# A change to a kernel

A Trainium2 kernel in Tile. Each change is traced through the code before it is run; then its result is given, and at the end why.

## The inputs

From the reference program:

~~~python
kernel_name = 'mk_prb_d1_jaxref_r8_84e0dd'
~~~

The reference program's inputs, by name, type and shape:

~~~text
L0_attn_x: float32 [4, 512, 256]
L0_attn_Wq: float32 [256, 256]
L0_attn_Wk: float32 [64, 256]
L0_attn_Wv: float32 [64, 256]
L0_attn_Wp: float32 [256, 256]
L0_ffn_gate_w: float32 [16, 256]
L0_ffn_w_gate_up: float32 [16, 256, 352]
L0_ffn_w_down: float32 [16, 176, 256]
L0_ffn_shared_gate_up: float32 [256, 704]
L0_ffn_shared_down: float32 [352, 256]
~~~

## The kernel

This version passes the check below. Parts that the changes do not touch are left out, as marked.

~~~python
import heapq
from contextlib import ExitStack
import numpy as np
import concourse.bass as bass
import concourse.tile as tile
from concourse import mybir
from concourse._compat import with_exitstack
from concourse.bass_types import dram_disjoint_views
from concourse.masks import make_identity
F32 = mybir.dt.float32
I32 = mybir.dt.int32
BF16 = mybir.dt.bfloat16
AF = mybir.ActivationFunctionType
ALU = mybir.AluOpType
AX = mybir.AxisListType
P = 128
B, T, H = 4, 512, 256
NT = T // P
NTT = B * NT
NH = H // P
G, C, D = 4, 4, 16
SLOT = 32
HEADS = G * C + G
NQK = HEADS * D
NV = G * D
E, TOPK, I, IR = 16, 2, 176, 64
IM = I - IR
SI = 2 * I
SK = -(-SI // P)
SM = SI // P * P
SR = (SI - SM) * 2 // 3
SQ = SI - SM - SR
NPROJ = NQK + NV + SLOT
WE = NH * SI + 2 * H
R, Q = P // 2, P // 4
NHALF = B * T * TOPK // R
NB = NHALF // 2 + E * Q // P
EPS = 1e-5
MASKED = -1e30
WHOLE = 1.5 * 2**23
class Plan:
    ENGINES = ("PE", "DVE", "ACT", "POOL", "SP")
    LATENCY = {"PE": 0.2, "DVE": 0.12, "ACT": 0.19, "POOL": 0.12, "SP": 0.1}
    SPAN, DENSE, WAKE = 3.4, 1.25, 0.06
    CHANGE = {
        "": 0.17, "rows32": 0.21, "cols64": 0.16, "cols32": 0.14, "rows64": 0.16, "rows64_cols32": 0.14
    }
    TURN, LAST = 0.85, 1000.0
    def __init__(self, rooms):
        self.ops = {}
        self.rooms = {pool: list(range(n)) for pool, n in rooms.items()}
        self.at = {}
    def op(
        self, key, engine, cost, run, after=(), takes=(), gives=(), wait=0.0, dense=0.0, form="",
    ):
        assert key not in self.ops, key
        self.ops[key] = dict(
            key=key, engine=engine, cost=cost, run=run, after=sorted(set(after), key=str),
            takes=list(takes), gives=list(gives), wait=wait, dense=dense, form=form,
        )
    def starts(self, turns, users):
        ops, after_turn, start = self.ops, {}, {}
# ... lines 63 to 80 left out
    def order(self, turns):
        ops = self.ops
# ... lines 83 to 100 left out
        fast, window, dense_in, form = False, 0, 0.0, ""
        def fits(o):
            need = {}
            for pool, *_ in o["takes"]:
                need[pool] = need.get(pool, 0) + 1
            return all(len(free[pool]) >= c for pool, c in need.items())
        while events:
            now = events[0][0]
            while events and events[0][0] <= now + 1e-9:
# ... lines 110 to 112 left out
                elif kind == "free":
                    free[k[0]][self.at[k]] = now
            while now >= (window + 1) * self.SPAN:
                fast = dense_in >= self.DENSE
                dense_in, window = 0.0, window + 1
            for e in self.ENGINES:
                if idle_at[e] > now + 1e-9:
                    continue
                if e == "PE":
                    line = [k for k in turns[turn : turn + 1] if k in ready[e]]
                else:
                    line = sorted(ready[e], key=start.get)
                k = next((k for k in line if fits(ops[k])), None)
# ... lines 126 to 129 left out
                for pool in {name[0] for name in o["takes"]}:
                    names = [name for name in o["takes"] if name[0] == pool]
                    oldest = sorted(free[pool], key=free[pool].get)[: len(names)]
                    for name, i in zip(names, reversed(oldest)):
                        del free[pool][i]
                        self.at[name] = i
                cost = o["cost"] * (2.0 if e == "PE" and not fast else 1.0)
                if e == "PE":
                    if o["form"] != form:
# ... lines 139 to 150 left out
                for u in users.get(k, ()):
                    left[u] -= 1
                    at = end if ops[u]["engine"] == e and not o["wait"] else seen
                    seen_at[u] = max(seen_at[u], at)
                    if left[u] == 0:
                        n += 1
# ... lines 157 to 164 left out
def turns_of(text):
    keys = (word.split(".") for word in text.split())
    return [(name, *map(int, numbers)) for name, *numbers in keys]
TURNS = turns_of("""
# ... lines 169 to 197 left out
):
    nc = tc.nc
    const = ctx.enter_context(tc.tile_pool(name="const", bufs=1))
    dram = ctx.enter_context(tc.tile_pool(name="dram", bufs=1, space=bass.MemoryType.DRAM))
    psum = ctx.enter_context(tc.tile_pool(name="psum", bufs=1, space=bass.MemoryType.PSUM))
    def sbuf(name, shape, dtype=F32):
        return const.tile([P, *shape], dtype, name=name)
    banks = [psum.tile([P, T], F32, name=f"bank_{i}") for i in range(8)]
# ... lines 206 to 209 left out
        yt=(4, [TOPK, H]),
    )
    bufs = {k: [sbuf(f"{k}_{i}", s) for i in range(n)] for k, (n, s) in shapes.items()}
    plan = Plan({"bank": 8} | {k: n for k, (n, _) in shapes.items()})
    def bank(*name):
        return banks[plan.at["bank", *name]]
    def buf(pool, *name):
        return bufs[pool][plan.at[(pool, *name)]]
    xn = [sbuf(f"xn_{b}", [NT, H]) for b in range(B)]
    xnT = sbuf("xnT", [NH, B * T])
    w_in_sb = sbuf("w_in_sb", [NH, NPROJ])
    cos_sb, sin_sb = sbuf("cos_sb", [NT, D]), sbuf("sin_sb", [NT, D])
    w_sh_sb = sbuf("w_sh_sb", [NH, 2 * SI])
    w_sd_sb = sbuf("w_sd_sb", [SK, H])
    w_p_sb = sbuf("w_p_sb", [NH, H])
    x_d = dram.tile([NB + B * T, H], F32, name="x_d")
    y_d = dram.tile([NB + TOPK * B * T, H], F32, name="y_d")
    y_of = dram_disjoint_views(y_d, NB)
    ident, not_after, ones = sbuf("ident", [P]), sbuf("not_after", [P], BF16), sbuf("ones", [P], BF16)
    mask = sbuf("mask", [T])
    minus_half = sbuf("minus_half", [NT])
    passing = sbuf("passing", [2 * HEADS * D])
    junks = [sbuf("junk", [T]), passing[:, :T]]
    junk, turns_of_junk = junks[0], iter(range(B * NT * G * C))
    straight = passing[:, : HEADS * D].rearrange("p (h d) -> p h d", d=D)
    crossed = passing[:, HEADS * D :].rearrange("p (h d) -> p h d", d=D)
    picks = bufs["yt"][0].rearrange("p k (t e) -> p k t e", e=E)
    going_on = bufs["yt"][1][:, 0, :]
    work = bufs["yt"][1][:, 1, :].rearrange("p (t e) -> p t e", e=E)
    others = bufs["yt"][2][:, 0, :].rearrange("p (t e) -> p t e", e=E)
    both, until = (bufs["xr"][m].bitcast(BF16)[:, : NTT * E] for m in range(2))
    going_on = going_on.bitcast(BF16)[:, : NTT * E]
    turned_logits = [bufs["ys"][b][:, :P] for b in range(B)]
    tops, places_of = sbuf("tops", [TOPK, NTT]), sbuf("places_of", [TOPK, NTT])
    exps, end = sbuf("exps", [NTT, E + 1]), sbuf("end", [2, E])
    share = sbuf("share", [TOPK, NTT])
    row_of, block_of = sbuf("row_of", [TOPK, NTT], BF16), sbuf("block_of", [TOPK, NTT], BF16)
    behind_halves, owner = sbuf("behind_halves", [1]), sbuf("owner", [1], I32)
    goal, token = sbuf("goal", [NB], I32), sbuf("token", [NB], I32)
    counts, small = {}, {"loaded": sbuf("loaded", [NT])}
    def shared_in(cols):
        nc.sync.dma_start(
            out=w_sh_sb[:, :, cols], in_=w_sh.rearrange("(c p) n -> p c n", p=P)[:, :, cols]
        )
    def setup():
        nc.gpsimd.memset(minus_half, -0.5)
        nc.scalar.activation(small["loaded"], minus_half, AF.Silu)
        nc.vector.memset(junk, 1.0)
        for t in range(NT):
            queue = (nc.sync, nc.scalar)[t % 2]
            queue.dma_start(out=xn[0][:, t, :], in_=x[0, t * P : (t + 1) * P])
        nc.sync.dma_start(out=xn[1], in_=x[1].rearrange("(t p) h -> p t h", p=P))
        nc.scalar.dma_start(out=w_in_sb, in_=w_in.rearrange("(c p) n -> p c n", p=P))
        shared_in(slice(0, SM))
        nc.scalar.dma_start(out=cos_sb, in_=cos.rearrange("(t p) d -> p t d", p=P))
        nc.scalar.dma_start(out=sin_sb, in_=sin.rearrange("(t p) d -> p t d", p=P))
        for b in range(2, B):
            nc.sync.dma_start(out=xn[b], in_=x[b].rearrange("(t p) h -> p t h", p=P))
        shared_in(slice(SM, 2 * SI))
        for k in range(SK):
            m = min(P, SI - k * P)
            nc.sync.dma_start(out=w_sd_sb[:m, k, :], in_=w_sd[k * P : k * P + m, :])
        nc.sync.dma_start(out=w_p_sb, in_=w_p.rearrange("c p n -> p c n"))
        make_identity(nc, ident)
    def warmed(m):
        nc.tensor.matmul(bank("warm"), ident, junk, start=True, stop=True)
    def counted(name, shape, pattern, base=0, step=0, dtype=F32):
        whole = sbuf(f"{name}_i", shape, I32)
        nc.gpsimd.iota(whole, pattern=pattern, base=base, channel_multiplier=step)
        t = sbuf(name, shape, dtype)
        nc.gpsimd.tensor_copy(t, whole)
        counts[name] = t
    def pads_of_heads(of):
        for t in of:
            nc.gpsimd.memset(t, 0.0)
            nc.gpsimd.memset(t[:, C * G :, D : D + 1], 1.0)
    def pads_of_maxima():
        for t in bufs["mx"]:
            nc.gpsimd.memset(t, 0.0)
    def pads_of_values():
        for t in bufs["v"]:
            nc.gpsimd.memset(t, 0.0)
            nc.gpsimd.memset(t[:, :, :, D : D + 1], 0.5)
    def masks():
        nc.gpsimd.memset(mask, 0.0)
        nc.gpsimd.affine_select(
            out=mask[:, T - P :],
            in_=mask[:, T - P :],
            compare_op=ALU.is_ge,
            fill=MASKED,
            base=0,
            pattern=[[-1, P]],
            channel_multiplier=1,
        )
    def for_ranks():
        nc.gpsimd.memset(not_after, -1.0)
        nc.gpsimd.affine_select(
            out=not_after,
            in_=not_after,
            compare_op=ALU.is_ge,
            fill=0.0,
            base=0,
            pattern=[[-1, P]],
            channel_multiplier=1,
        )
        nc.gpsimd.memset(going_on, 1.0)
        nc.gpsimd.memset(going_on.rearrange("p (e t) -> p e t", t=NTT)[:, :, 0:1], 0.0)
        nc.gpsimd.memset(ones, 1.0)
    def numbers():
        counted("starts", [1], [[1, 1]], step=R)
        counted("quarters", [1], [[1, 1]], base=(R - Q) * NHALF, step=Q)
        counted("rows", [P], [[1, P]], dtype=BF16)
        counted("blocks", [NB], [[1, NB]], dtype=BF16)
        counted("firsts", [TOPK, NTT], [[P, TOPK * NTT]], dtype=BF16)
        counted("behind", [1], [[1, 1]], base=NB, step=1)
    def scratch(name, b, shape, dtype=F32):
        if (name, b) not in small:
            small[name, b] = sbuf(f"{name}_{b}", shape, dtype)
        return small[name, b]
    def moments(b, t):
        mv = scratch("mv", b, [NT, 2])
        st = scratch("st", t % 2, [6])
        nc.vector.bn_stats(st, xn[b][:, t, :])
        nc.vector.bn_aggr(mv[:, t, :], st)
    def variances(b, t):
        nc.vector.tensor_scalar(
            scratch("rstd", b, [NT])[:, t], scratch("mv", b, [NT, 2])[:, t, 1], EPS, None, ALU.add
        )
    def roots(b, t):
        rstd = scratch("rstd", b, [NT])[:, t]
        nc.gpsimd.tensor_tensor(rstd, rstd, minus_half[:, t], ALU.pow)
    def shifts(b, t):
        nc.vector.scalar_tensor_tensor(
            out=scratch("shift", b, [NT])[:, t],
            in0=scratch("mv", b, [NT, 2])[:, t, 0],
            scalar=-1.0,
            in1=scratch("rstd", b, [NT])[:, t],
            op0=ALU.mult,
            op1=ALU.mult,
        )
    def norm(b, t):
        x_t, at = xn[b][:, t, :], slice(t, t + 1)
        rstd, shift = (scratch(name, b, [NT])[:, at] for name in ("rstd", "shift"))
        if norm_engine(b, t) == "ACT":
            nc.scalar.activation(x_t, x_t, AF.Identity, bias=shift, scale=rstd)
        else:
            nc.gpsimd.tensor_scalar(x_t, x_t, rstd, shift, ALU.mult, ALU.add)
    def norm_stored(b):
        nc.sync.dma_start(
            out=x_d[NB + b * T : NB + (b + 1) * T].rearrange("(t p) h -> p t h", p=P), in_=xn[b]
        )
    def nothing_stored():
        for rows_d in (x_d, y_d):
            nc.sync.dma_start(
                out=rows_d[:NB], in_=bufs["qk"][-1][:NB, :8, :].rearrange("p g s -> p (g s)")
            )
    def tiles_of(b, m):
        return range(m, m + 1) if b == 0 else range(2 * m, 2 * m + 2)
    def norm_turned(b, m):
        of = tiles_of(b, m)
        tp = bank("xnT", b, m)[:, : NH * len(of) * P].rearrange("p (c t) -> p c t", c=NH)
        for i, t in enumerate(of):
            for c in range(NH):
                nc.tensor.transpose(
                    tp[:, c, i * P : (i + 1) * P], xn[b][:, t, c * P : (c + 1) * P], ident
                )
    def norm_kept(b, m):
        of = tiles_of(b, m)
        nc.scalar.copy(
            xnT[:, :, b * T + of[0] * P : b * T + (of[-1] + 1) * P],
            bank("xnT", b, m)[:, : NH * len(of) * P].rearrange("p (c t) -> p c t", c=NH),
        )
    def logits_turned(b):
        for c in range(NH):
            for t in range(NT):
                nc.tensor.matmul(
                    bank("lgT", b)[t * SLOT : (t + 1) * SLOT, :P],
                    w_in_sb[:, c, NQK + NV :],
                    xnT[:, c, b * T + t * P : b * T + (t + 1) * P],
                    start=(c == 0),
                    stop=(c == NH - 1),
                )
    def logits_kept(b):
        nc.scalar.copy(turned_logits[b], bank("lgT", b)[:, :P])
    def logits(m):
        for b in range(2):
            nc.tensor.transpose(
                bank("lg", m)[:, b * P : (b + 1) * P], turned_logits[2 * m + b], ident
            )
    some_experts, all_experts = [P, NTT // 2, E], [P, NTT, E]
    def choose(m):
        tiles = slice(m * NTT // 2, (m + 1) * NTT // 2)
        logits = bank("lg", m)[:, : 2 * P].rearrange("p (n s) -> p n s", s=SLOT)[:, :, :E]
        scored, rest = work[:, tiles], others[:, tiles]
        def wide(a):
            return a.unsqueeze(2).to_broadcast(some_experts)
        def first_largest(k, of):
            top, least = tops[:, k, tiles], places_of[:, k, tiles]
            nc.vector.tensor_reduce(top, of, AX.X, ALU.max)
            nc.vector.tensor_tensor(scored, of, wide(top), ALU.is_equal)
            nc.vector.scalar_tensor_tensor(
                out=scored,
                in0=scored,
                scalar=-4.0 * E,
                in1=counts["places"].unsqueeze(1).to_broadcast(some_experts),
                op0=ALU.mult,
                op1=ALU.add,
            )
            nc.vector.tensor_reduce(least, scored, AX.X, ALU.min)
            nc.vector.tensor_tensor(picks[:, k, tiles], scored, wide(least), ALU.is_equal)
        first_largest(0, logits)
        nc.vector.scalar_tensor_tensor(
            out=rest, in0=picks[:, 0, tiles], scalar=MASKED, in1=logits, op0=ALU.mult, op1=ALU.add
        )
        nc.vector.tensor_tensor(
            exps[:, tiles, :E], logits, wide(tops[:, 0, tiles]), ALU.subtract
        )
        first_largest(1, rest)
        nc.vector.tensor_tensor(
            both.rearrange("p (e t) -> p t e", t=NTT)[:, tiles],
            picks[:, 0, tiles],
            picks[:, 1, tiles],
            ALU.add,
        )
        nc.vector.tensor_tensor(
            exps[:, tiles, E], tops[:, 1, tiles], tops[:, 0, tiles], ALU.subtract
        )
    def counted_up():
        nc.vector.tensor_tensor_scan(until, going_on, both, 0.0, ALU.mult, ALU.add)
    def exponents():
        nc.scalar.activation(exps, exps, AF.Exp)
    def shares():
        den = sbuf("den", [NTT])
        nc.vector.tensor_reduce(den, exps[:, :, :E], AX.X, ALU.add)
        nc.vector.reciprocal(den, den)
        nc.vector.tensor_scalar(share[:, 0, :], den, 0.5, None, ALU.mult)
        nc.vector.tensor_tensor(share[:, 1, :], share[:, 0, :], exps[:, :, E], ALU.mult)
    def ranks():
        rank = bank("rank")
        view = rank[:, : NTT * E].rearrange("p (t e) -> p t e", e=E)
        chosen = both.rearrange("p (e t) -> p t e", t=NTT)
        nc.tensor.matmul(view, not_after, chosen, start=True, stop=False, skip_group_check=True)
        up_to = until.rearrange("p (e t) -> p t e", t=NTT)
        nc.tensor.matmul(view, ones, up_to, start=False, stop=False, skip_group_check=True)
        nc.tensor.matmul(
            rank[:, NTT * E : (NTT + 1) * E],
            ones,
            up_to[:, NTT - 1, :],
            start=False,
            stop=True,
            skip_group_check=True,
        )
    def nearest(out, of, more, unit):
        nc.vector.tensor_scalar(out, of, more, 1.0 / unit, ALU.add, ALU.mult)
        nc.vector.tensor_scalar(out, out, WHOLE, None, ALU.add)
    def rows_of_choices():
        rank = bank("rank")
        total = rank[:, NTT * E : (NTT + 1) * E]
        over, taken, odd, first, onward = (
            sbuf(nm, [E]) for nm in ("over", "taken", "odd", "first", "onward")
        )
        nearest(over, total, Q / 2 - 0.5, Q)
        nc.vector.tensor_scalar(odd, over, -WHOLE, float(Q), ALU.add, ALU.mult)
        nearest(over, odd, -0.5 * Q, R)
        nc.vector.tensor_scalar(taken, over, -WHOLE, float(R), ALU.add, ALU.mult)
        nc.vector.tensor_tensor_scan(end[:, 0, :], ones[:, :E], taken, 0.0, ALU.mult, ALU.add)
        nc.vector.tensor_tensor(odd, odd, taken, ALU.subtract)
        nc.vector.tensor_tensor(first, end[:, 0, :], taken, ALU.subtract)
        nc.vector.tensor_scalar(
            behind_halves, end[:, 0, E - 1 : E], float(R * NHALF), None, ALU.max
        )
        nc.vector.tensor_tensor_scan(end[:, 1, :], ones[:, :E], odd, 0.0, ALU.mult, ALU.add)
        nc.vector.tensor_scalar(end[:, 1, :], end[:, 1, :], behind_halves, None, ALU.add)
        nc.vector.tensor_tensor(onward, end[:, 1, :], odd, ALU.subtract)
        nc.vector.tensor_tensor(onward, onward, end[:, 0, :], ALU.subtract)
        ranks_of = rank[:, : NTT * E].rearrange("p (t e) -> p t e", e=E)
        nc.vector.tensor_tensor(
# ... lines 487 to 491 left out
        nc.vector.tensor_tensor(
            work, ranks_of, first.unsqueeze(1).to_broadcast(all_experts), ALU.add
        )
        nc.vector.tensor_tensor(work, work, others, ALU.add)
        nc.vector.tensor_tensor(
            picks.rearrange("p k t e -> p k (t e)"),
# ... lines 498 to 501 left out
        slot, start = sbuf("slot", [TOPK, NTT]), sbuf("start", [TOPK, NTT])
        nc.vector.tensor_reduce(slot, picks, AX.X, ALU.add)
        nearest(start, slot, 0.5 - P / 2, P)
        nc.vector.tensor_scalar(block_of, start, -WHOLE, None, ALU.add)
        nc.vector.tensor_scalar(start, start, -WHOLE, float(P), ALU.add, ALU.mult)
        nc.vector.tensor_tensor(row_of, slot, start, ALU.subtract)
    def owners():
        past, owner_f, beyond = sbuf("past", [2 * E]), sbuf("owner_f", [1]), sbuf("beyond", [1])
        starts = sbuf("starts_of", [1])
        nc.vector.tensor_tensor(starts, counts["starts"], counts["quarters"], ALU.min)
        nc.vector.tensor_scalar(
            past, end.rearrange("p h e -> p (h e)"), starts, None, ALU.is_le
        )
        nc.vector.tensor_reduce(owner_f, past, AX.X, ALU.add)
        nc.vector.tensor_scalar(beyond, owner_f, float(E), -float(E), ALU.is_ge, ALU.mult)
        nc.vector.tensor_tensor(owner_f, owner_f, beyond, ALU.add)
        nc.vector.tensor_scalar(owner_f, owner_f, float(E - 1), None, ALU.min)
        nc.vector.tensor_copy(owner, owner_f)
    def hot_rows(k):
        flat = buf("pr", "marks", k).rearrange("p g q -> p (g q)").bitcast(BF16)
        return flat[:, : NTT * P].rearrange("p (t r) -> p t r", r=P)
    def hot_blocks(k):
        flat = buf("pr", "marks", k).rearrange("p g q -> p (g q)").bitcast(BF16)
        flat, n = flat[:, NTT * P :], NTT * NB
        return flat[:, : 2 * n].rearrange("p (t v n) -> p t v n", v=2, n=NB), flat[
            :, 2 * n : 3 * n
        ].rearrange("p (t n) -> p t n", n=NB)
    def rows_marked(k):
        nc.vector.tensor_tensor(
            hot_rows(k),
            counts["rows"].unsqueeze(1).to_broadcast([P, NTT, P]),
            row_of[:, k, :].unsqueeze(2).to_broadcast([P, NTT, P]),
            ALU.is_equal,
        )
# ... lines 536 to 551 left out
    def entered(k):
        for t in range(NTT):
            nc.tensor.matmul(
                bank("table")[:, : 2 * NB],
                hot_rows(k)[:, t, :],
                hot_blocks(k)[0][:, t, :, :].rearrange("p v n -> p (v n)"),
                start=(k == 0 and t == 0),
                stop=(k == TOPK - 1 and t == NTT - 1),
            )
    def table_kept():
        goals, of_token = sbuf("goals", [NB]), sbuf("of_token", [NB])
        nc.vector.tensor_copy(goals, bank("table")[:, NB : 2 * NB])
        nc.vector.tensor_tensor(goals, goals, bank("table")[:, :NB], ALU.add)
        nc.vector.tensor_scalar(
            of_token, goals, float(NB + B * T), -float(B * T), ALU.is_ge, ALU.mult
        )
        nc.vector.tensor_tensor(token, of_token, goals, ALU.add)
        nc.vector.tensor_tensor(goals, goals, counts["blocks"], ALU.max)
        nc.vector.tensor_copy(goal, goals)
    def project(n):
        pj = bank("proj", n)
        for c in range(NH):
            nc.tensor.matmul(
                pj[:, : NQK + NV],
                xnT[:, c, n * P : (n + 1) * P],
                w_in_sb[:, c, : NQK + NV],
                start=(c == 0),
                stop=(c == NH - 1),
            )
    def rotate(n):
# ... lines 582 to 586 left out
        for h in range(2):
# ... lines 588 to 592 left out
            )
        nc.vector.tensor_tensor(buf("qk", n)[:, :, :D], straight, crossed, ALU.add)
    def values_kept(n):
        v = bank("proj", n)[:, NQK : NQK + NV].rearrange("p (g d) -> p g d", d=D)
        nc.scalar.copy(buf("v", n // NT)[:, n % NT, :, :D], v)
    def q_turned(n):
        tq, qk = bank("qT", n), buf("qk", n)
        for c in range(C):
            nc.tensor.transpose(
                tq[:, c * P : (c + 1) * P],
                qk[:, c * G : (c + 1) * G, :].rearrange("p g s -> p (g s)"),
                ident,
            )
    def q_kept(n):
        nc.scalar.copy(buf("qT", n), bank("qT", n).rearrange("p (c q) -> p c q", c=C))
    def k_turned(n):
        qk = buf("qk", n)
        nc.tensor.transpose(
            bank("kT", n)[:, :P], qk[:, C * G :, :].rearrange("p g s -> p (g s)"), ident
        )
    def k_kept(n):
        t = n % NT
        nc.scalar.copy(buf("kT", n // NT)[:, t * P : (t + 1) * P], bank("kT", n)[:, :P])
    def scores(n, first):
        w, qT, kT = (n % NT + 1) * P, buf("qT", n), buf("kT", n // NT)
        for c in range(first, first + SCORED[n % NT]):
            at = slice((c - first) * w, (c - first + 1) * w)
            for g in range(G):
                rows = slice(g * SLOT, g * SLOT + D)
                nc.tensor.matmul(
                    bank("sc", n, first, g)[:, at], qT[rows, c, :], kT[rows, :w], start=True, stop=True
                )
    def maximum(n, c, g):
        i = n % NT
        w, first = (i + 1) * P, c - c % SCORED[i]
        nc.vector.tensor_tensor_reduce(
            out=junks[next(turns_of_junk) % 2][:, :w],
            in0=bank("sc", n, first, g)[:, (c - first) * w : (c - first + 1) * w],
            in1=mask[:, T - w :],
            scale=-1.0,
            scalar=3e38,
            op0=ALU.add,
            op1=ALU.min,
            accum_out=buf("mx", n)[:, g * C + c : g * C + c + 1],
        )
    def maxima_turned(n):
        for m in range(NT):
            rows = slice(m * SLOT, (m + 1) * SLOT)
            nc.vector.transpose(buf("mxT", n)[:SLOT, rows], buf("mx", n)[rows, :])
    def maxima_placed(n):
        nc.scalar.dma_start(out=buf("qT", n)[D::SLOT], in_=buf("mxT", n)[: G * C])
    def scores_turned(n, j):
        qT, kT = buf("qT", n), buf("kT", n // NT)
        for g in range(G):
            rows = slice(g * SLOT, g * SLOT + D + 1)
            nc.tensor.matmul(
                bank("st", n, j, g),
                kT[rows, j * P : (j + 1) * P],
                qT[rows, :, :].rearrange("p c q -> p (c q)"),
                start=True,
                stop=True,
            )
    def weights(n, j, g):
        nc.scalar.activation(
            buf("pr", n, j)[:, g, :], bank("st", n, j, g), AF.Exp, scale=1.0 / D**0.5
        )
    def masked(n, g):
        pr = buf("pr", n, n % NT)[:, g, :]
        nc.gpsimd.affine_select(
            out=pr,
            in_=pr,
            compare_op=ALU.is_ge,
            fill=0.0,
            base=0,
            pattern=[[0, C], [1, P]],
            channel_multiplier=-1,
        )
    def sums(n, j, start, stop):
        av, pr, v = bank("av", n), buf("pr", n, j), buf("v", n // NT)
        for g in reversed(range(G)):
            nc.tensor.matmul(
                av[g * SLOT : (g + 1) * SLOT, :], v[:, j, g, :], pr[:, g, :], start=start, stop=stop
            )
    def sums_turned(n):
        nc.vector.transpose(buf("avs", n), bank("av", n))
    def normalise(n):
        at = buf("avs", n).rearrange("p (r x s) -> p r x s", r=C // NH, s=SLOT)
        den = scratch("pden", n % 2, [C // NH, NH * NT])
        nc.vector.reciprocal(den, at[:, :, :, D])
        nc.vector.tensor_tensor(
            buf("attn", n).rearrange("p (x r d) -> p r x d", r=C // NH, d=D),
            at[:, :, :, :D],
            den.unsqueeze(3).to_broadcast([P, C // NH, NH * NT, D]),
            ALU.mult,
        )
    def attn_turned(n):
        nc.vector.transpose(buf("attnT", n), buf("attn", n))
    def shared_product(of, b, first, m):
        for c in range(NH):
            nc.tensor.matmul(
                of,
                w_sh_sb[:, c, first : first + m],
                xnT[:, c, b * T : (b + 1) * T],
                start=(c == 0),
                stop=(c == NH - 1),
            )
    def shared_half(nm, b, k):
        shared_product(bank(nm, b, k), b, SM * (nm == "su") + k * P, P)
    def shared_rest(b):
        shared_product(bank("s64", b)[: 2 * SR], b, 2 * SM, 2 * SR)
    def shared_ends(p):
        for c in range(NH):
            for m in range(2):
                b = 2 * p + m
                nc.tensor.matmul(
                    bank("s32", p)[m * 2 * SQ : (m + 1) * 2 * SQ],
                    w_sh_sb[:, c, 2 * (SM + SR) :],
                    xnT[:, c, b * T : (b + 1) * T],
                    start=(c == 0),
                    stop=(c == NH - 1),
                )
    def shared_parts(b, k):
        hs = buf("hs", b)
        if k < SK - 1:
            return hs[:, k, :], bank("sg", b, k), bank("su", b, k)
        if k == SK - 1:
            rest = bank("s64", b)
            return hs[:SR, k, :], rest[:SR], rest[SR : 2 * SR]
        at = b % 2 * 2 * SQ
        ends = bank("s32", b // 2)
        return hs[SR : SR + SQ, SK - 1, :], ends[at : at + SQ], ends[at + SQ : at + 2 * SQ]
    def shared_tanh(b, k):
        hs, gate, _ = shared_parts(b, k)
        nc.scalar.activation(hs, gate, AF.Tanh, scale=0.5)
    def shared_gate(b, k):
        hs, gate, _ = shared_parts(b, k)
        nc.vector.scalar_tensor_tensor(
            out=hs, in0=hs, scalar=1.0, in1=gate, op0=ALU.add, op1=ALU.mult
        )
    def shared_up(b, k):
        hs, _, up_of = shared_parts(b, k)
        nc.vector.tensor_tensor(hs, hs, up_of, ALU.mult)
    def shared_silu(b, k):
        hs, gate, _ = shared_parts(b, k)
        nc.scalar.activation(hs, gate, AF.Silu)
    def up_kept(b, k):
        nc.scalar.copy(buf("pr", "up", b)[:, k, :], bank("su", b, k))
    def doubled(b, k):
        hs, _, up_of = shared_parts(b, k)
        nc.vector.scalar_tensor_tensor(
            out=hs,
            in0=hs,
            scalar=2.0,
            in1=up_of if k >= SK - 1 else buf("pr", "up", b)[:, k, :],
            op0=ALU.mult,
            op1=ALU.mult,
        )
    def tokens(n):
        return slice(n % NT * P, (n % NT + 1) * P)
    def input_again(n):
        nc.sync.dma_start(out=buf("xr", n), in_=x[n // NT, tokens(n), :])
# ... lines 754 to 768 left out
    def place_of(n):
        return xn[n // NT][:, n % NT, :]
    def add_input(n, base):
        nc.vector.scalar_tensor_tensor(
            out=place_of(n), in0=bank("o", n)[:, :H], scalar=0.5, in1=base, op0=ALU.mult, op1=ALU.add
        )
    def results_in(n):
        nc.sync.dma_start(
            out=buf("yt", n),
            in_=y_d[NB:].rearrange("(k t p) h -> t p k h", k=TOPK, p=P)[n],
        )
    def results_added(n, other):
        for k in range(TOPK):
            nc.vector.scalar_tensor_tensor(
                out=other,
                in0=buf("yt", n)[:, k, :],
                scalar=share[:, k, n : n + 1],
                in1=other,
                op0=ALU.mult,
                op1=ALU.add,
            )
    def written(n):
        nc.sync.dma_start(out=out[n // NT, tokens(n), :], in_=place_of(n))
    def rows_in(k):
        nc.gpsimd.indirect_dma_start(
            out=buf("xs", k),
            out_offset=None,
            in_=x_d,
            in_offset=bass.IndirectOffsetOnAxis(ap=token[:, k : k + 1], axis=0),
        )
    def parts(k):
        return (2, R, 2 * k) if k < NHALF // 2 else (4, Q, NHALF + 4 * (k - NHALF // 2))
    def weights_in(k, m):
        at = parts(k)[2] + m
        e = nc.sync.value_load(owner[at : at + 1, 0:1], min_val=0, max_val=E - 1)
        nc.sync.dma_start(
            out=buf("we", k, m), in_=w_e[k % 2 if k < NHALF // 2 else 0][bass.ds(e, 1)].rearrange("o p n -> (o p) n")
        )
    def rows_turned(k):
        for c in range(NH):
            nc.tensor.transpose(
                bank("xsT", k)[:, c * P : (c + 1) * P], buf("xs", k)[:, c * P : (c + 1) * P], ident
            )
    def rows_kept(k):
        nc.scalar.copy(buf("xsT", k).rearrange("p c t -> p (c t)"), bank("xsT", k)[:, :H])
    def up(k):
        n, size, _ = parts(k)
        for c in range(NH):
            for m in range(n):
                rows = slice(m * size, (m + 1) * size)
                nc.tensor.matmul(
                    bank("gu", k)[rows, :SI],
                    buf("xsT", k)[:, c, rows],
                    buf("we", k, m)[:, c * SI : (c + 1) * SI],
                    start=(c == 0),
                    stop=(c == NH - 1),
                )
    def group(k):
        return k // 2 if k < NHALF // 2 else k - NHALF // 4
    def blocks_of(p):
        first = 2 * p if p < NHALF // 4 else p + NHALF // 4
        return list(enumerate(range(first, first + (2 if p < NHALF // 4 else 1))))
    def inner(k):
        return buf("h", group(k))[:, k % 2 if k < NHALF // 2 else 0, :]
    def up_tanh(k):
        nc.scalar.activation(inner(k), bank("gu", k)[:, :I], AF.Tanh, scale=0.5)
    def up_gate(k):
        h, gu = inner(k), bank("gu", k)
        nc.vector.scalar_tensor_tensor(
            out=h, in0=h, scalar=1.0, in1=gu[:, :I], op0=ALU.add, op1=ALU.mult
        )
        nc.vector.tensor_tensor(h, h, gu[:, I:SI], ALU.mult)
    def inner_turned(p):
        h, hT = buf("h", p), bank("hT", p)
        n = len(blocks_of(p))
        h = h.rearrange("p m i -> p (m i)")
        for m in range(n):
            cols = slice(m * (I + IR), m * (I + IR) + IM)
            nc.tensor.transpose(hT[:IM, (m + 1) * P : (m + 2) * P], h[:, cols], ident)
        nc.tensor.transpose(hT[: n * IR, :P], h[:, IM : IM + n * IR], ident)
    def inner_kept(p):
        n = len(blocks_of(p))
        flat = buf("hT", p).rearrange("p c t -> p (c t)")
        for rows, cols in ((n * IR, slice(0, P)), (IM, slice(P, (n + 1) * P))):
            nc.scalar.copy(flat[:rows, cols], bank("hT", p)[:rows, cols])
    def down(p):
        for i, k in blocks_of(p):
            n, size, _ = parts(k)
            for m in range(n):
                rows = slice(m * size, (m + 1) * size)
                nc.tensor.matmul(
                    bank("y", k)[rows, :H],
                    buf("hT", p)[:IM, 1 + i, rows],
                    buf("we", k, m)[:IM, NH * SI : NH * SI + H],
                    start=True,
                    stop=False,
                )
    def down_rest(p):
        for i, k in blocks_of(p):
            n, size, _ = parts(k)
            of = slice(i * IR, (i + 1) * IR)
            for m in range(n):
                rows = slice(m * size, (m + 1) * size)
                nc.tensor.matmul(
                    bank("y", k)[rows, :H],
                    buf("hT", p)[of, 0, rows],
                    buf("we", k, m)[of, NH * SI + H :],
                    start=False,
                    stop=True,
                )
    def results_kept(k):
        nc.scalar.copy(buf("ys", "y", k), bank("y", k)[:, :H])
    def results_out(k):
        nc.gpsimd.indirect_dma_start(
            out=y_of[k],
            out_offset=bass.IndirectOffsetOnAxis(ap=goal[:, k : k + 1], axis=0),
            in_=buf("ys", "y", k),
            in_offset=None,
        )
    WARM = 4
    ASIDE = (0, 1, 2)
    LATE = (12, 13, 14)
    SCORED = [T // ((i + 1) * P) for i in range(NT)]
    def norm_engine(b, t):
        return "POOL" if b > 0 and t % 2 else "ACT"
    def op(key, engine, cost, run, *args, **more):
        plan.op(key, engine, cost, lambda: run(*args), **more)
    for m, (key, cost, run) in enumerate((
        ("pads_of_heads", 2.2, lambda: pads_of_heads(bufs["qk"][:3])),
        ("last_pads_of_heads", 0.75, lambda: pads_of_heads(bufs["qk"][3:])),
        ("pads_of_values", 1.3, pads_of_values), ("pads_of_maxima", 0.5, pads_of_maxima),
        ("masks", 1.5, masks), ("places", 0.4, lambda: counted("places", [E], [[1, E]])),
        ("for_ranks", 1.9, for_ranks), ("numbers", 2.0, numbers),
    )):
        op((key,), "POOL", cost, run, after=[("root", 0, NT - 1)] * (m > 0))
    op(("nothing",), "SP", 1.0, nothing_stored, after=[("last_pads_of_heads",)], wait=2.0)
    op(("begun",), "SP", 0.0, lambda: None, wait=1.8)
    for m in range(WARM):
        op(
            ("warm", m), "PE", 0.86, warmed, m, dense=0.8,
            after=[("begun",)] if m == 0 else [("warm", m - 1)],
            takes=[("bank", "warm")] * (m == 0), gives=[("bank", "warm")],
        )
    ready = {1: 6.3, 2: 9.8, 3: 11.8}
    turned = {b: [("xnTs", b, m) for m in range(NT if b == 0 else 2)] for b in range(B)}
    for name, at in (("w_in", 7.0), ("w_sg", 7.8), ("w_su", 13.2)):
        op((name,), "SP", 0.0, lambda: None, wait=at)
    for b in range(B):
        for t in range(NT) if b == 0 else (0,):
            op(("x", b, t), "SP", 0.0, lambda: None, wait=ready[b] if b else (3.2, 3.2, 3.9, 3.9)[t])
        for t in range(NT):
            op(("mv", b, t), "DVE", 0.6, moments, b, t, after=[("x", b, t if b == 0 else 0)])
        for ts in [slice(t, t + 1) for t in range(NT)] if b == 0 else [slice(0, NT)]:
            of = range(NT)[ts]
            t = of[0]
            op(
                ("var", b, t), "DVE", 0.1, variances, b, ts, after=[("mv", b, t) for t in of]
            )
            op(("root", b, t), "POOL", 0.6, roots, b, ts, after=[("var", b, t)])
            op(("shift", b, t), "DVE", 0.1, shifts, b, ts, after=[("root", b, t)])
            for u in of:
                e = norm_engine(b, u)
                op(
                    ("norm", b, u), e, {"ACT": 0.5, "POOL": 0.54}[e], norm, b, u,
                    after=[("shift", b, t)],
                )
        for m in range(len(turned[b])):
            op(
                ("xnT", b, m), "PE", 0.22 * len(tiles_of(b, m)), norm_turned, b, m, dense=0.2,
                after=[("norm", b, t) for t in tiles_of(b, m)], takes=[("bank", "xnT", b, m)],
            )
            op(
                ("xnTs", b, m), "ACT", 0.26 if b == 0 else 0.48, norm_kept, b, m,
                after=[("xnT", b, m)], gives=[("bank", "xnT", b, m)],
            )
        op(
            ("stored", b), "SP", 0.5, norm_stored, b, wait=3.6,
            after=[("norm", b, t) for t in range(NT)],
        )
        op(
            ("lgT", b), "PE", 0.45, logits_turned, b, form="cols32", dense=0.4,
            after=[*turned[b], ("w_in",)],
            takes=[("bank", "lgT", b)],
        )
        op(
            ("lgTs", b), "ACT", 0.16, logits_kept, b, after=[("lgT", b)],
            gives=[("bank", "lgT", b)],
        )
    for m in range(2):
        op(
            ("lg", m), "PE", 0.22, logits, m, dense=0.2,
            after=[("lgTs", 2 * m + b) for b in range(2)], takes=[("bank", "lg", m)],
        )
        op(
            ("choose", m), "DVE", 4.3, choose, m,
            after=[("lg", m), ("places",), ("for_ranks",)], gives=[("bank", "lg", m)],
        )
    chosen = [("choose", m) for m in range(2)]
    op(("until",), "DVE", 0.7, counted_up, after=chosen)
    silus = [("silu", b, k) for b in ASIDE for k in range(SK + (b < 2))]
    op(("exps",), "ACT", 1.8, exponents, after=chosen + silus)
    op(
        ("rank",), "PE", 0.35, ranks, dense=0.3, after=[("until",)],
        takes=[("bank", "rank")],
    )
    op(("shares",), "DVE", 1.0, shares, after=[("exps",)])
    op(
        ("rows",), "DVE", 6.55, rows_of_choices, after=[("rank",)], gives=[("bank", "rank")],
    )
    op(("owners",), "DVE", 1.4, owners, after=[("rows",), ("numbers",)])
    for k in range(TOPK):
        op(
            ("at", k), "DVE", 1.9, blocks_marked, k,
            after=[("rows",), ("numbers",)], takes=[("pr", "marks", k)],
        )
        op(
            ("hot", k), "DVE", 2.2, rows_marked, k, after=[("at", k)],
        )
        op(
            ("enter", k), "PE", 1.1, entered, k, dense=0.5,
            after=[("hot", k)] + [("enter", 0)] * k,
            takes=[("bank", "table")] * (k == 0), gives=[("pr", "marks", k)],
        )
    op(
        ("table",), "DVE", 1.3, table_kept, after=[("enter", TOPK - 1)],
        gives=[("bank", "table")],
    )
    blocks_done = [("res", k) for k in range(NB)]
    for n in range(NTT):
        b, i = n // NT, n % NT
        mine = turned[b]
        op(
            ("proj", n), "PE", 1.285, project, n, dense=1.28,
            after=[turned[b][i if b == 0 else i // 2], ("w_in",)], takes=[("bank", "proj", n)],
        )
        op(
            ("rot", n), "DVE", 1.5, rotate, n,
            after=[("proj", n), ("pads_of_heads",), ("last_pads_of_heads",)], takes=[("qk", n)], gives=[("bank", "proj", n)],
        )
        op(
            ("v", n), "ACT", 0.11, values_kept, n,
                after=[("proj", n), ("pads_of_values",)] + [("v", b * NT)] * (i > 0),
            takes=[("v", b)] * (i == 0), gives=[("bank", "proj", n)],
        )
        op(
            ("kT", n), "PE", 0.11, k_turned, n, dense=0.1,
            after=[("rot", n)], takes=[("bank", "kT", n)], gives=[("qk", n)],
        )
        op(
            ("kTs", n), "ACT", 0.155, k_kept, n, gives=[("bank", "kT", n)],
            after=[("kT", n)] + [("kTs", b * NT)] * (i > 0), takes=[("kT", b)] * (i == 0),
        )
        op(
            ("qT", n), "PE", 0.435, q_turned, n, dense=0.43, after=[("rot", n)],
            takes=[("bank", "qT", n), ("qT", n), ("mx", n)], gives=[("qk", n)],
        )
        op(
            ("qTs", n), "ACT", 0.48, q_kept, n,
            after=[("qT", n)], gives=[("bank", "qT", n)],
        )
        keys = [("kTs", m) for m in range(b * NT, n + 1)]
        together = SCORED[i]
        for c in range(0, C, together):
            op(
                ("sc", n, c), "PE", (0.225, 0.435, 0.65, 0.86)[i] * together, scores, n, c,
                form="rows32", dense=0.1 * (i + 1) * together, after=[("qTs", n), *keys],
                takes=[("bank", "sc", n, c, g) for g in range(G)], gives=[("qT", n), ("kT", b)],
            )
            for g in reversed(range(G)):
                for m in reversed(range(c, c + together)):
                    op(
                        ("max", n, m, g), "DVE", (0.21, 0.345, 0.485, 0.617)[i], maximum, n, m, g,
                        after=[("sc", n, c), ("pads_of_maxima",)], gives=[("bank", "sc", n, c, g)],
                    )
        found = [("max", n, c, g) for c in range(C) for g in range(G)]
        op(
            ("mxT", n), "DVE", 0.87, maxima_turned, n, after=found,
            takes=[("mxT", n)], gives=[("mx", n)],
        )
        op(
            ("placed", n), "ACT", 0.5, maxima_placed, n,
            after=[("mxT", n)], gives=[("mxT", n)], wait=5.0,
        )
        for q, j in enumerate([i, *range(i)]):
            op(
                ("st", n, j), "PE", 0.86, scores_turned, n, j, form="rows32", dense=0.45,
                after=[("placed", n), *keys],
                takes=[("bank", "st", n, j, g) for g in range(G)] + [("pr", n, j)],
                gives=[("qT", n), ("kT", b)],
            )
            for g in range(G):
                op(
                    ("pr", n, j, g), "ACT", 0.485, weights, n, j, g,
                    after=[("st", n, j), ("exps",)],
                    gives=[("bank", "st", n, j, g)],
                )
            if j == i:
                for g in range(G):
                    op(
                        ("mask", n, g), "POOL", 0.6, masked, n, g,
                        after=[("pr", n, i, g)],
                    )
        masks = [("mask", n, g) for g in range(G)]
        last = None
        for q, j in enumerate([*range(i), i]):
            op(
                ("sum", n, j), "PE", 0.86, sums, n, j, q == 0, q == i, form="cols32", dense=0.75,
                after=[("pr", n, j, g) for g in range(G)] + masks * (j == i)
                + [("v", m) for m in range(b * NT, n + 1)] + ([last] if last else []),
                takes=[("bank", "av", n)] * (q == 0), gives=[("pr", n, j), ("v", b)],
            )
            last = ("sum", n, j)
        op(
            ("avs", n), "DVE", 0.74, sums_turned, n, after=[last],
            takes=[("avs", n)], gives=[("bank", "av", n)],
        )
        op(
            ("attn", n), "DVE", 0.75, normalise, n, after=[("avs", n)],
            takes=[("attn", n)], gives=[("avs", n)],
        )
        op(
            ("attnT", n), "DVE", 0.4, attn_turned, n, after=[("attn", n)],
            takes=[("attnT", n)], gives=[("attn", n)],
        )
# ... lines 1093 to 1098 left out
        op(
            ("xr", n), "SP", 0.5, input_again, n, wait=2.3, takes=[("xr", n)],
            after=[("attn", n)] if not late else [("yt", n)],
        )
        op(
# ... lines 1104 to 1107 left out
        if not late:
            op(
                ("in", n), "DVE", 0.5, lambda n=n: add_input(n, buf("xr", n)),
                after=[("o", n), ("xr", n), *spent], gives=[("bank", "o", n), ("xr", n)],
            )
            op(
                ("fin", n), "DVE", 1.12, lambda n=n: results_added(n, place_of(n)),
                after=[("in", n), ("yt", n)], gives=[("yt", n)],
            )
            op(("out", n), "SP", 0.5, written, n, after=[("fin", n)], wait=2.5)
        else:
            op(
                ("fin", n), "DVE", 1.12, lambda n=n: results_added(n, buf("xr", n)),
                after=[("xr", n), ("yt", n)], gives=[("yt", n)],
            )
            op(
                ("in", n), "DVE", 0.5, lambda n=n: add_input(n, buf("xr", n)),
                after=[("o", n), ("fin", n), *spent], gives=[("bank", "o", n), ("xr", n)],
            )
            op(("out", n), "SP", 0.5, written, n, after=[("in", n)], wait=2.5)
    for b in range(B):
# ... lines 1129 to 1137 left out
        for k in range(SK + 1):
# ... lines 1139 to 1145 left out
            elif k == SK:
                gate = up_of = ends
            else:
                op(
                    gate, "PE", 1.72, shared_half, "sg", b, k, dense=1.7,
# ... lines 1151 to 1160 left out
            if b in ASIDE:
                early = k < SK or b < 2
                if early:
# ... lines 1164 to 1166 left out
                    )
                else:
                    op(
                        ("sgt", b, k), "ACT", 0.49, shared_tanh, b, k, after=[*started, ("exps",)],
                    )
                    op(
                        ("sg*", b, k), "DVE", 0.6, shared_gate, b, k, after=[("sgt", b, k)],
                    )
                if apart:
# ... lines 1176 to 1179 left out
                op(
                    ("su*", b, k), "DVE", 0.6, doubled if early else shared_up, b, k,
                    after=[("suk", b, k) if apart else up_of, ("silu" if early else "sg*", b, k)],
                    gives=[("pr", "up", b) if apart else ("bank", *up_of)],
                )
                continue
# ... lines 1186 to 1188 left out
            op(
                ("sg*", b, k), "DVE", 0.75, shared_gate, b, k, after=[("sgt", b, k)],
                gives=[("bank", *gate)],
            )
            op(
                ("su*", b, k), "DVE", 0.75, shared_up, b, k,
                after=[up_of, ("sg*", b, k)], gives=[("bank", *up_of)],
            )
    for k in range(NB):
        p, first, blocks = group(k), k == blocks_of(group(k))[0][1], [k for _, k in blocks_of(group(k))]
        form, rest = {2: ("cols64", "rows64"), 4: ("cols32", "rows64_cols32")}[parts(k)[0]]
# ... lines 1200 to 1204 left out
        op(
            ("get", k), "POOL", 1.3, rows_in, k, wait=4.8,
            after=[("table",)] + [("stored", b) for b in range(B)], takes=[("xs", k)],
        )
# ... lines 1209 to 1223 left out
        )
        op(("gu*", k), "DVE", 0.65, up_gate, k, after=[("gut", k)], gives=[("bank", "gu", k)])
        if first:
            op(
# ... lines 1228 to 1247 left out
        op(
            ("res", k), "POOL", 1.3, results_out, k, after=[("ys", k)], wait=6.5,
            gives=[("ys", "y", k)],
        )
    run = plan.order(TURNS)
    with tc.manual_schedule(
        engines={getattr(mybir.EngineType, e) for e in ("PE", "DVE", "Activation", "Pool", "SP")}
    ):
        setup()
        for o in run:
            o["run"]()
def _rotation():
    half = D // 2
    inv = (np.float32(1.0) / np.float32(10000.0) ** (np.arange(half, dtype=np.float32) / np.float32(half)))
    ang = np.arange(T, dtype=np.float32)[:, None] * inv.astype(np.float32)[None, :]
    c, s = np.cos(ang), np.sin(ang)
    return np.concatenate([c, c], 1).astype(np.float32), np.concatenate([-s, s], 1).astype(np.float32)
def kernel(**inputs):
# ... lines 1266 to 1274 left out
    def panels(first, rest):
        blank = [np.zeros((E, P, H), np.float32) for _ in range(2)]
        blank[0][:, :IM] = down[:, first : first + IM]
        blank[1][:, rest[0] : rest[0] + IR] = down[:, rest[1] : rest[1] + IR]
        return np.concatenate([gate_up, *blank], axis=2)
# ... lines 1280 to 1299 left out
    args = [
        nc.dram_tensor(k, v.shape, mybir.dt.from_np(v.dtype), kind="ExternalInput").ap()
        for k, v in arrays.items()
    ]
    out = nc.dram_tensor("out", (B, T, H), F32, kind="ExternalOutput").ap()
# ... lines 1305 to 1309 left out
~~~

## The check

Each version is built for the chip and then run in the instruction-level simulator with its race detector on. The run must end, and the outputs must be finite and agree with the reference within bounds. A version can fail by a data race, a semaphore race, a deadlock, NaN or inf, wrong values, a read of memory that it has not written, or a refusal by the build. The simulator fills memory that was never written with NaN and refuses most reads of bytes that still belong to an earlier tile. Tile gives a tile its slot at its first write; tiles of one tag take their slots in the order in which the code first writes them, while other ready work may be reordered; a deadlock over slots is found when the kernel is built. The race detector takes semaphore waits and drains, with what follows from them, as order. Queue order serves between TensorE's matmuls and transposes, except in the row-tile case below; on another engine it does not order a compute instruction's write after an earlier compute instruction's read, whatever the distance. It also counts as data races, when nothing orders them, two engines on one PSUM bank and 32-partition quadrant, reads included; two matmuls from different row tiles of one tiling mode into one bank and quadrant; and two Pool instructions in which different Q7 cores both read or both write the same 16 partitions, the cores being counted from each operand's start partition. A wait on an engine's compute instruction covers its earlier compute instructions. Most reads of SBUF or PSUM bytes last written under another tensor's name are refused, padding included.

## Change 1, to the kernel above

~~~diff
--- before.py
+++ after.py
@@ -337,7 +337,9 @@
         )
     def roots(b, t):
         rstd = scratch("rstd", b, [NT])[:, t]
-        nc.gpsimd.tensor_tensor(rstd, rstd, minus_half[:, t], ALU.pow)
+        nc.gpsimd.tensor_scalar(
+            rstd, scratch("mv", b, [NT, 2])[:, t, 1], EPS, -0.5, ALU.add, ALU.pow
+        )
     def shifts(b, t):
         nc.vector.scalar_tensor_tensor(
             out=scratch("shift", b, [NT])[:, t],
@@ -351,7 +353,11 @@
         x_t, at = xn[b][:, t, :], slice(t, t + 1)
         rstd, shift = (scratch(name, b, [NT])[:, at] for name in ("rstd", "shift"))
         if norm_engine(b, t) == "ACT":
-            nc.scalar.activation(x_t, x_t, AF.Identity, bias=shift, scale=rstd)
+            if b == 0:
+                mean = scratch("mv", b, [NT, 2])[:, at, 0]
+                nc.vector.tensor_scalar(x_t, x_t, mean, rstd, ALU.subtract, ALU.mult)
+            else:
+                nc.scalar.activation(x_t, x_t, AF.Identity, bias=shift, scale=rstd)
         else:
             nc.gpsimd.tensor_scalar(x_t, x_t, rstd, shift, ALU.mult, ALU.add)
     def norm_stored(b):
@@ -929,7 +935,7 @@
             for u in of:
                 e = norm_engine(b, u)
                 op(
-                    ("norm", b, u), e, {"ACT": 0.5, "POOL": 0.54}[e], norm, b, u,
+                    ("norm", b, u), e if b else "DVE", {"ACT": 0.5, "POOL": 0.54}[e if b else "ACT"], norm, b, u,
                     after=[("shift", b, t)],
                 )
         for m in range(len(turned[b])):
~~~

### Trace

1. The diff, in order.
 - `roots(b, t)`: the Pool `tensor_tensor(... pow)` becomes a Pool `tensor_scalar` from `mv[:, t, 1]` into `rstd[:, t]`, with EPS and -0.5.
 - `norm(b, t)`: for b = 0, the ACT Identity becomes a DVE `tensor_scalar` in place on `xn[0][:, t, :]`, with `mean` and `rstd`.
 - The `("norm", 0, u)` plan entry moves to "DVE", cost 0.5. Entries for b > 0 keep engine and cost.
 - No pool, tag, bank or tile shape changes.

2. Operands of the new root. `mv` is [128, 4, 2] fp32 in SBUF and `rstd` is [128, 4]. For b = 0 the slices are 0:1, 1:2, 2:3 and 3:4, so input and output are [128, 1]. For b = 1 to 3 the slice is 0:4, giving [128, 4] with input step 2 elements. `variances` already forms the same view pair. GpSimd reads and writes SBUF only here, and both scalars are immediates. The argument order matches `nc.gpsimd.tensor_scalar(x_t, x_t, rstd, shift, ALU.mult, ALU.add)`. `pow` already ran on this engine in the two-tensor form; whether the scalar form is accepted there, the Trainium skill does not say. No printed rule excludes it.

3. Is EPS added twice, since `variances` still writes var + EPS into `rstd`? The root now reads `mv[..., 1]`, the raw variance, and overwrites `rstd`. The result is (var + EPS)^-0.5, once. The `variances` output is dead.

4. Does the dead DVE write race the Pool write to the same `rstd` bytes? The plan has `("root", b, t)` after `("var", b, t)`, so the code issues var first, and Tile tracks write-after-write on the tile between DVE and Pool. The read of `mv` after `bn_aggr` is a tracked read-after-write too. For b = 1, `after=[("mv", b, t) for t in of]` on var puts all four `bn_aggr` before the root. Every byte of column 1 is written under the name `mv_b` first.

5. New norm, t = 0. `at = slice(0, 1)`, so `mean = mv[:, 0:1, 0]` is [128, 1] and `rstd` is [128, 1]. The Trainium skill, on VectorE scalar operands, requires two pointer scalars of one instruction to share a dtype; both are fp32. All operands start at partition 0, so no quadrant mismatch arises. At t = 3, `mv[:, 3:4, 0]` is in bounds.

6. Values. The old form was x·rstd + (-mean·rstd). The new form is (x - mean)·rstd, with `subtract` taking in minus scalar, as `tensor_scalar` has no reverse flag set. These are equal apart from fp32 rounding.

7. In-place use: input and output are the same bytes with the same pattern. The second-port hazard the skill describes concerns partial overlap with a shift. Here the overlap is exact, so each port overwrites only what it has read.

8. Is the DVE write of `xn[0][:, t]` ordered after `bn_stats` read it on the same engine? Queue order would not count. The root on Pool waits for `bn_aggr` and var on DVE, which covers the earlier `bn_stats`; norm then waits for the root through `rstd`. The chain DVE to Pool to DVE closes it.

9. Downstream of norm: `norm_turned` transposes on PE and `norm_stored` reads by DMA. Both list `("norm", b, t)` in `after`, so they are issued later, and Tile draws the waits from DVE in place of ACT. The removed ACT instruction took with it only the ACT wait on shift; `shift` for b = 0 is now written and unread, which is harmless.

10. Neighbours: `norm` for b > 0 still uses `shift` and `rstd` as before. `minus_half` is still read by the Silu in `setup`, so its memset keeps a user. On Pool every operand starts at partition 0, so each Q7 core keeps its own 16 partitions across the changed pair.

11. Plan. `order` and `starts` are partly left out, as is TURNS. DVE gets four more items of 0.5 early and ACT loses four; slot choices in `plan.at` may shift. PE turns are fixed text. Could `xr` reuse destroy `both`? For tiles outside `LATE`, `input_again` needs attn, which needs sums in a PE turn; that turn's relation to `rank` lies in the unprinted TURNS, and this diff does not alter it. The norm entries take and give no slot, so they add no circular wait. Tile computes waits from the issued order, whatever slots result.

12. Weighing: no fault found. The riskiest new access is the in-place DVE norm over bytes read by `bn_stats`, closed by the wait on `("root", b, t)` through `rstd`. Residual risk lies in the builder accepting add then pow on Pool, and in the plan's changed timing. The forecast is a pass.

Verdict before the run: it passes the check (chance of passing: 86 in 100).

### Result

The version was refused by the build.

~~~text
AssertionError: tensor_scalar on nc.gpsimd: op0=add and op1=pow must each be one of bypass, add, subtract, mult, max, min, is_equal, is_gt, is_ge, is_le, is_lt, the Pool engine's TENSOR_SCALAR op set (neuron-cc: NCC_IXCG966 "Instruction engine check failed (Pool)"; a bit-vector op pair is a Vector-engine-only form there, NCC_IBIR766). not_equal and the bit-vector ops run on nc.vector.tensor_scalar; divide, pow, mod and abs_max on neither engine's tensor_scalar
  line 1312, in kernel: tile_attn_moe_block(tc, *args, out)
  line 1264, in tile_attn_moe_block: o["run"]()
  line 901, in <lambda>: plan.op(key, engine, cost, lambda: run(*args), **more)
  line 340, in roots: nc.gpsimd.tensor_scalar(
~~~

## Trying a fix

The build refuses `roots`, line 340, where the change calls `nc.gpsimd.tensor_scalar` with `EPS, -0.5, ALU.add, ALU.pow`. The message gives op0=add and op1=pow; add is in Pool's set for this instruction, pow is not, and neither engine's `tensor_scalar` takes pow. Steps 2 and 12 left this acceptance open without settling it. Moving the call to DVE would therefore not help. A repair needs the power by another form. `variances` still writes variance plus EPS into `rstd`, and the earlier Pool `tensor_tensor` raised that to `minus_half`, -0.5. Restoring that call undoes only the faulty line and makes the `variances` result used again. Keeping the read of `mv` would need an extra addition. The DVE norm stays; no other printed call uses pow.

~~~diff
--- before.py
+++ after.py
@@ -338,7 +338,5 @@
     def roots(b, t):
         rstd = scratch("rstd", b, [NT])[:, t]
-        nc.gpsimd.tensor_scalar(
-            rstd, scratch("mv", b, [NT, 2])[:, t, 1], EPS, -0.5, ALU.add, ALU.pow
-        )
+        nc.gpsimd.tensor_tensor(rstd, rstd, minus_half[:, t], ALU.pow)
     def shifts(b, t):
         nc.vector.scalar_tensor_tensor(
~~~

The restored call is the one that passed before, and EPS enters once, through `variances`. The norm for b = 0 uses subtract and mult on `nc.vector.tensor_scalar` with two fp32 [128, 1] operands, and its write follows `bn_stats` through the root on Pool. What the first refusal may have hidden is the DVE norm itself, or a changed slot choice in `plan.at` beside the aliased `xr`, `yt` and `ys` buffers. No printed line points to either, so a pass is likely. Chance of passing: 88 in 100.

The patched version passed the check.

The run confirms that the refusal is gone and that the DVE norm for b = 0 passes beside the restored root; the patched version was not run on a chip. The patch cures the fault for the check. It gives up the root's direct read of `mv`, with the addition of `EPS` and the power in one Pool instruction, and keeps the moved norm. No other printed place needs mending.

## Why change 1 failed

The build's message states the deciding rule: each op of a `tensor_scalar` on `nc.gpsimd` must be in the Pool engine's own set for that instruction. The assertion fires when the plan's `o["run"]()` reaches `roots`, so shapes, values and ordering play no part. Before the change, the two-tensor form, with the exponent read from `minus_half`, kept the power outside that rule.

On a chip. The build refuses this version, so no program exists and nothing reaches a chip.

The trace in hindsight. Step 2 went wrong. It noted that "`pow` already ran on this engine in the two-tensor form", found nothing that settled the scalar form, and closed on "No printed rule excludes it". That took the legality of one op in one instruction form as a sign for another, and the absence of a rule as leave. The match with `norm`'s `tensor_scalar` covered argument order only; its ops are `ALU.mult, ALU.add`. Step 9 has a slip that did not decide the result: the removed ACT instruction read `rstd` and `x_t` as well as `shift`, so the wait on `shift` was not the only dependence it carried.

The printed code gave a warning: the kernel keeps a whole tile, `minus_half`, filled with -0.5, and spends a separate DVE instruction in `variances`, and `roots` takes the power from these in tensor-tensor form; the only other reader of `minus_half` in the printed code is the Silu in `setup`. A constant exponent read from a tile suggests that the immediate form is barred, though it does not prove it.

Step 12 did name "the builder accepting add then pow on Pool" as residual risk, yet rated a pass likely. The patched version, which keeps the DVE norm, bears out steps 5 to 8 as far as the check goes.

To carry over. When a change folds a `tensor_tensor` op into `tensor_scalar` on `nc.gpsimd`, check each ALU op against that instruction's own set: `pow` is accepted in the first form here and refused in the second, which by the message takes it on neither Pool nor the Vector engine. A tile filled with a constant exponent is a hint that the immediate form may not be available.
